# A change to a kernel

A Trainium2 kernel in raw Bass. Each change is traced through the code before it is run; then its result is given, and at the end why.

## The inputs

From the reference program:

~~~python
kernel_name = 'mk_gnn_preln_d2_gnn_r16_6fbc54'
~~~

The reference program's inputs, by name, type and shape:

~~~text
x: float32 [6250, 64]
src: int32 [200000]
dst: int32 [200000]
edge_attr_16: float32 [200000, 16]
L0_gnn_Wl1: float32 [64, 64]
L0_gnn_Wr1: float32 [64, 64]
L0_gnn_a1: float32 [4, 16]
L0_gnn_b1: float32 [64]
L0_gnn_Wl2: float32 [64, 64]
L0_gnn_Wr2: float32 [64, 64]
L0_gnn_a2: float32 [4, 16]
L0_gnn_b2: float32 [64]
L0_gnn_Wl3: float32 [64, 64]
L0_gnn_Wr3: float32 [64, 64]
L0_gnn_a3: float32 [4, 16]
L0_gnn_b3: float32 [64]
L1_gnn_W_edge: float32 [64, 16]
L1_gnn_b_edge: float32 [64]
L1_gnn_W1: float32 [64, 64]
L1_gnn_b1: float32 [64]
L1_gnn_gamma: float32 [64]
L1_gnn_beta: float32 [64]
L1_gnn_W2: float32 [64, 64]
L1_gnn_b2: float32 [64]
~~~

## The kernel

This version passes the check below. Parts that the changes do not touch are left out, as marked.

~~~python
from contextlib import ExitStack
import numpy as np
import concourse.bass as bass
from concourse import mybir
ALU = mybir.AluOpType
ACT = mybir.ActivationFunctionType
# ... lines 7 to 12 stand in the diff
N, C, H, O = 6250, 64, 4, 16
E, KE = 200000, 16
LAYERS = 3
G = 16
# ... lines 17 to 32 stand in the diff
HALF = HO // 2 + 1
V = H * HO
TW = C + H
WW = TW + C
ROW = V + H
# ... lines 38 to 44 left out
def build(nc, t):
    with ExitStack() as ctx:
        def sb(name, shape, dt=F32):
            return ctx.enter_context(nc.sbuf_tensor("sb_" + name, shape, dt))
        def sem(name):
            return ctx.enter_context(nc.semaphore(name))
        def two(name):
            return [sem(f"{name}{k}") for k in range(2)]
        xl_table = nc.dram_tensor("xl_table", (NB, TW), F32, kind="Internal").ap()
        xr_table = nc.dram_tensor("xr_table", (NB, C), F32, kind="Internal").ap()
        marks = nc.dram_tensor("marks", (EP + NB, C), F32, kind="Internal").ap()
        state_rows = nc.dram_tensor("state_rows", (EP + 1 + P, ROW), F32, kind="Internal").ap()
        agg_rows = nc.dram_tensor("agg_rows", (EP + 1 + P, C), F32, kind="Internal").ap()
# ... lines 58 to 72 stand in the diff
        ranks_i = sb("ranks_i", [P, 2, B], I32)
# ... lines 74 to 80 stand in the diff
        dst_before_i = wide[:, B * SR + J:B * SR + 2 * J].bitcast(I32)
# ... lines 82 to 102 stand in the diff
        w_gat = sb("w_gat", [C, LAYERS, WW])
        wa = sb("wa", [C, LAYERS, C])
# ... lines 105 to 137 left out
        xl = sb("xl", [P, 2, G, TW])
# ... lines 139 to 143 left out
        lr = sb("lr", [P, G, C])
        e_in = sb("e_in", [P, 2, H, G1])
# ... lines 146 to 156 stand in the diff
        v_heads = v_turn[:, 0:C, :].rearrange("p (o h) g -> p g h o", h=H)
        v_denom = v_turn[:, C:V, :]
        v_lin = v_in[:, 0:C, :]
        lin_run = s_run[:, 0:C, :]
        zT = wide[0:C, 0:NB]
        uT = wide[0:C, NB:2 * NB]
        pG = ctx.enter_context(nc.psum_tensor("pG", [P, 4, 512], F32))
        pT, pP = pG[:, 0:2, :], pG[:, 2:4, :]
        pB = ctx.enter_context(nc.psum_tensor("pB", [P, 2048], F32))
        xr = pB[:, 0:C * G].rearrange("p (c g) -> p c g", g=G)
        at = C * G
        f_flat = pB[:, at:at + HALF * H * G1]
        f_half = f_flat.rearrange("p (o h g) -> p o h g", h=H, g=G1)
        at += HALF * H * G1
        w_turn = pB[:, at:at + H * G].rearrange("p (h g) -> p h g", h=H)
        a_turn = pB[:, at + H * G:at + H * G + C]
        pE = pB[:, 0:1024]
        same_half = pB[:, C * G:C * G + C // 2 * G1]
# ... lines 175 to 178 left out
        s_zero, s_filled, s_wblk0 = sem("zeros_ready"), sem("tables_zeroed"), sem("w_blk_zeroed")
# ... lines 180 to 189 left out
        s_hT, s_hTc, s_pp, s_xlxr = sem("h_turned"), sem("hT_copied"), sem("xlxr_product"), sem("xlxr_copied")
        s_tab_l, s_tab_r = sem("xl_table_out"), sem("xr_table_out")
# ... lines 192 to 198 stand in the diff
        s_idx, s_mark, s_xl = two("idx_in"), two("mark_in"), two("xl_gathered")
        s_passed = sem("waits_passed")
# ... lines 201 to 208 stand in the diff
        s_rarg, s_rexp, s_rsc, s_rback = sem("run_args"), sem("run_exps"), sem("run_scans"), sem("run_carries_back")
# ... lines 210 to 222 left out
        def chain(eng, signal, base=0):
            count = [0]
            def done(ins):
                count[0] += 1
                ins.then_inc(signal, 1)
            def last():
                eng.wait_ge(signal, base + count[0])
            return done, last, count
        K_TURN, K_ENDS, K_NODE = 5, 11, 4 * GROUPS
        block = ctx.enter_context(nc.Block())
        @block.sync
        def _(sp):
# ... lines 235 to 269 left out
            for k in range(2):
                sp.dma_start(code[k], codes[k, :].partition_broadcast(P)).then_inc(s_code[k], 16)
# ... lines 272 to 278 stand in the diff
                             marks_runs[:, bass.ds(turn * (G * C), G * C)]).then_inc(s_mark[k], 16)
            def load_attr(turn, k):
                sp.dma_start(attr[:, k, :], t["attr_t"][bass.ds(turn, 1)].rearrange("a p q -> (a p) q")).then_inc(s_attr[k], 16)
# ... lines 282 to 288 stand in the diff
                    sp.wait_ge(s_xr, turn_all + 1)
# ... lines 290 to 317 stand in the diff
                    load_code(2 * i + (4 + k), k)
# ... lines 319 to 326 stand in the diff
                    for k in range(2):
                        attention_loads(l * TURNS + 2 * i + k, l * PAIRS + i, 2 * i + (2 + k), k, False, False)
# ... lines 329 to 340 stand in the diff
                    sp.wait_ge(s_pg[1], 2 * i + (LAYERS * TURNS + k + 1))
                    load_hot(2 * i + (2 + k), k)
# ... lines 343 to 345 left out
            for g in range(GROUPS):
                sl = slice(g * GB, (g + 1) * GB)
# ... lines 348 to 351 left out
        def _(pool):
# ... lines 353 to 364 left out
            def turn_gathers(use, k, blocks):
                pool.wait_ge(s_used[k], use)
                pool.wait_ge(s_idx[k], (use + 1) * 16)
                pool.sem_inc(s_passed, 1)
                for j in blocks:
                    gather(xl[:, k, j, :], xl_table, idx[:, k, j:j + 1]).then_inc(s_xl[k], 16)
            with pool.Fori(0, LAYERS) as l:
# ... lines 372 to 388 left out
                pool.sem_inc(s_passed, 1)
# ... lines 390 to 402 stand in the diff
            pool.wait_ge(s_mend, LAYERS + 1)
# ... lines 404 to 413 left out
        def _(pe):
# ... lines 415 to 420 left out
            def pe_gather(copied, q, k):
                pe.wait_ge(s_rows[q], copied)
# ... lines 423 to 432 stand in the diff
                    pe.wait_ge(s_h, l * GROUPS + (g + 1))
                    pe.wait_ge(s_hTc, l * GROUPS + g)
                    pe.sem_inc(s_passed, 1)
                    for i in range(GB):
                        product = pe.transpose(place(pT, i)[0:C, :], h[:, g * GB + i, :], ident[:, :])
# ... lines 438 to 441 left out
                    for i in range(GB):
                        product = pe.matmul(product_place(i), hT[:, i, :], w_gat[:, bass.ds(l, 1), :].rearrange("c a w -> c (a w)"),
                                            start=True, stop=True)
                    product.then_inc(s_pp, 1)
                pe.wait_ge(s_parts, (l + 1) * GROUPS)
# ... lines 447 to 458 stand in the diff
                pe.transpose(pT[0:V, 0, 0:P], fin_s[:, :], ident[:, :])
                pe.transpose(pT[0:V, 0, P:2 * P], fin_m[:].rearrange("p o h -> p (o h)"), ident[:, :]).then_inc(s_finT, 1)
# ... lines 461 to 469 left out
            pe.sem_inc(s_passed, 1)
            with pe.Fori(0, PAIRS) as i:
                for k in range(2):
# ... lines 473 to 480 stand in the diff
                    for q in range(2):
                        product = pe.matmul(pE[:, q * 512:(q + 1) * 512], attr[:, k, q * P:(q + 1) * P], w_blk[:, :],
# ... lines 483 to 502 left out
            for g in range(GROUPS):
# ... lines 504 to 506 left out
                for i in range(GB):
                    b = g * GB + i
                    product = pe.matmul(pT[:, i // 4, (i % 4) * P:(i % 4) * P + C], zT[:, b * P:(b + 1) * P], w2t[:, :],
                                        start=True, stop=True)
                product.then_inc(s_o, 1)
        @block.scalar
        def _(act):
# ... lines 514 to 520 stand in the diff
                act.dma_start(table[ZERO_ROW + 1:ZERO_ROW + 1 + P, :], zeros[:, 0:width]).then_inc(s_filled, 16)
            with act.Fori(0, J * C // (B * C)) as i:
                act.dma_start(marks_runs[:, bass.ds(i * (B * C), B * C)], zeros[:, 0:B * C]).then_inc(s_filled, 16)
            act.wait_ge(s_std, 1)
            act.activation(stat[:, 2, :], stat[:, 1, :], ACT.Sqrt).then_inc(s_std, 1)
            def rows_copied(selected, used, q, k):
                act.wait_ge(s_sel[q], selected)
                act.wait_ge(s_used[k], used)
                lo, hi = SHARES[q]
                copy(xl[:, k, GD + lo:GD + hi, :], pG[:, lo:hi, 0:TW]).then_inc(s_rows[q], 1)
            def turn_masks(turn, k):
                copy(pick_turn[:, k], pick[:, :, bass.ds(turn * GE, GE)]).then_inc(s_mask, 1)
            def spread_same(scanned, turn):
                act.wait_ge(s_xr, scanned)
                copy(same_c[:, :, 1:G], same[:, bass.ds(turn, 1), 2:G1].to_broadcast([P, C, G - 1])).then_inc(s_same, 1)
            def spread_neg(turn):
                copy(neg_h[:, :, :], neg[:, bass.ds(turn, 1), :].to_broadcast([P, H, G1])).then_inc(s_e_carried, 1)
# ... lines 538 to 586 stand in the diff
                    copy(hT[:, 4:GB, :], pT[0:C, 1, 0:3 * P].rearrange("p (i q) -> p i q", i=3)).then_inc(s_hTc, 1)
                    act.wait_ge(s_pp, l * GROUPS + (g + 1))
                    for lo, both in ((0, pG[:, 2, 0:3 * WW]), (3, pG[:, 3, 0:3 * WW]), (6, pB[:, 0:WW])):
                        both = both.rearrange("p (i q) -> p i q", q=WW)
                        n = both.shape[1]
                        copy(XL[:, g * GB + lo:g * GB + lo + n, :], both[:, :, 0:TW])
                        ins = copy(XR[:, g * GB + lo:g * GB + lo + n, :], both[:, :, TW:WW])
                    ins.then_inc(s_xlxr, 1)
                act.wait_ge(s_masks, 1)
                act.wait_ge(s_start, l + 1)
                spread_same(l * TURNS, 0)
# ... lines 598 to 619 stand in the diff
                use = i + LAYERS * PAIRS
                turn = 2 * i + k
                turn_all = 2 * i + (k + LAYERS * TURNS)
                act.wait_ge(s_sel[0], turn_all)
# ... lines 624 to 645 stand in the diff
                copy(zT[:, (g * GB + 4) * P:(g + 1) * GB * P], pT[0:C, 1, 0:3 * P]).then_inc(s_zTc, 1)
                act.wait_ge(s_u, g + 1)
                for half, (lo, n) in enumerate(((0, 4), (4, 3))):
                    ins = act.activation(uT[:, (g * GB + lo) * P:(g * GB + lo + n) * P], pP[0:C, half, 0:n * P],
# ... lines 650 to 662 left out
        def _(dve):
            tt, ts, cp, red = dve.tensor_tensor, dve.tensor_scalar, dve.tensor_copy, dve.tensor_reduce
            def over(ap, n):
                return ap.unsqueeze(len(ap.shape)).to_broadcast(list(ap.shape) + [n])
# ... lines 667 to 669 left out
            def layernorm(dst, src, std_before, done, last):
# ... lines 671 to 676 left out
                ts(stat[:, 1, :], stat[:, 1, :], 1.0 / C, EPS, ALU.mult, ALU.add).then_inc(s_std, 1)
                dve.wait_ge(s_std, std_before + 2)
# ... lines 679 to 685 stand in the diff
            dve.memset(same[:, :, 0:1], 0.0)
# ... lines 687 to 770 left out
            done(tt(ranks_f[:, 3, :], ranks_f[:, 3, :], ranks_f[:, 1, :], ALU.subtract)); last()
            done(tt(ranks_f[:, 3, :], ranks_f[:, 3, :], ranks_f[:, 2, :], ALU.mult)); last()
            tt(first_edge[:, :], ranks_f[:, 1, :], ranks_f[:, 3, :], ALU.add).then_inc(s_index, 1)
# ... lines 774 to 785 stand in the diff
                dve.sem_inc(s_passed, 1)
                dve.wait_ge(s_pg[q], gathered)
                dve.sem_inc(s_passed, 1)
                lo, hi = SHARES[q]
                mask = [pick_turn[:, k, stage, lo:hi] for stage in range(3)]
                rows = pG[:, lo:hi, :]
                dve.copy_predicated(rows[:, :, 0:3 * TW], over(mask[0], 3 * TW), rows[:, :, 4 * TW:7 * TW]).then_inc(s_pick, 1)
                dve.wait_ge(s_pick, selects * 2 + 1)
                dve.sem_inc(s_passed, 1)
                dve.copy_predicated(rows[:, :, 0:2 * TW], over(mask[1], 2 * TW), rows[:, :, 2 * TW:4 * TW]).then_inc(s_pick, 1)
                dve.wait_ge(s_pick, selects * 2 + 2)
# ... lines 797 to 810 stand in the diff
                    dve.wait_ge(s_xr_carried, carried)
                dve.scalar_tensor_tensor(out=xr[:, :, 0], in0=xr_carry[:, :], scalar=same[:, turn, 1:2].rearrange("p a b -> p (a b)"), in1=mark[:, k, 0, :],
                                         op0=ALU.mult, op1=ALU.add).then_inc(s_xr_begun, 1)
                dve.wait_ge(s_xr_begun, turn_all + 1)
# ... lines 815 to 874 stand in the diff
                dve.wait_ge(s_xr_first, (l + 1) * 16)
                cp(xr_carry[:, :], xr_first[:, :]).then_inc(s_start, 1)
# ... lines 877 to 891 stand in the diff
            def run_ends(l):
                done, last, steps = chain(dve, s_ends, l * K_ENDS)
                done(cp(fin_s[:, :], s_run[:, :, G]))
# ... lines 895 to 939 left out
            done, last, steps = chain(dve, s_pro, prologue_steps)
# ... lines 941 to 950 stand in the diff
            def linear_turn(i, k, first=False):
                turn = 2 * i + k
# ... lines 953 to 968 stand in the diff
                dve.sem_inc(s_used[k], 1)
                dve.sem_inc(s_ea_used, 1)
            linear_turn(0, 0, first=True)
            linear_turn(0, 1)
            with dve.Fori(1, PAIRS) as i:
                for k in range(2):
# ... lines 975 to 981 stand in the diff
            dve.tensor_tensor_scan(rs[0:C, 1:P + 1], cont[0:C, :], pT[0:C, 0, 0:P], 0.0, ALU.mult, ALU.add).then_inc(s_rsc, 1)
# ... lines 983 to 985 left out
            for g in range(GROUPS):
                sl = slice(g * GB, (g + 1) * GB)
# ... lines 988 to 1021 left out
    src = np.zeros(EP, np.int32)
# ... lines 1023 to 1030 left out
    data = {
        "x_nodes": x_nodes,
        "src_edges": src.reshape(P, J),
        "dst_edges": dst[1:1 + EP].reshape(P, J),
        "dst_before": dst[0:EP].reshape(P, J),
        "dst_next_run": dst[1 + J::J].reshape(P, 1),
# ... lines 1037 to 1055 left out
    data = {k: np.ascontiguousarray(v) for k, v in data.items()}
# ... lines 1057 to 1061 left out
~~~

## The check

Each version is built for the chip and then run in the instruction-level simulator with its race detector on. The run must end, and the outputs must be finite and agree with the reference within bounds. A version can fail by a data race, a semaphore race, a deadlock, NaN or inf, wrong values, a read of memory that it has not written, or a refusal by the build. The simulator fills memory that was never written with NaN and refuses most reads of bytes that still belong to an earlier tile.

## Change 1, to the kernel above

~~~diff
--- before.py
+++ after.py
@@ -7,6 +7,7 @@
 AX = mybir.AxisListType
 F32 = mybir.dt.float32
 BF16 = mybir.dt.bfloat16
+F32R = mybir.dt.float32r
 I16 = mybir.dt.int16
 I32 = mybir.dt.int32
 P = 128
@@ -17,16 +18,17 @@
 J = 1568
 TURNS = J // G
 PAIRS = TURNS // 2
-SHARES = ((0, 2), (2, 3))
+SHARES = ((0, 2), (2, 4))
 GE = SHARES[-1][1]
 GD = G - GE
-GEL = (3, 3)
 EP = P * J
 B = 49
 NB = P * B
 GB = 7
 GROUPS = B // GB
 EC = GE * P
+HOT = GB * EC
+PARTS = 2
 ROUND = 1.5 * 2.0 ** 23
 G1 = G + 1
 HO = O + 1
@@ -58,15 +60,13 @@
         splitters = nc.dram_tensor("splitters", (SROWS,), I32, kind="Internal").ap()
         ranks = nc.dram_tensor("ranks", (1 + NB,), I32, kind="Internal").ap()
         codes = nc.dram_tensor("codes", (TURNS, EC), I16, kind="Internal").ap()
-        hots = nc.dram_tensor("hots", (TURNS, P, GB * EC), BF16, kind="Internal").ap()
+        hots = nc.dram_tensor("hots", (TURNS, P, HOT), F32, kind="Internal").ap()
         marks_runs = marks[0:EP, :].rearrange("(p j) c -> p (j c)", p=P)
         state_runs = state_rows[0:EP, :].rearrange("(p j) c -> p (j c)", p=P)
         agg_runs = agg_rows[0:EP, :].rearrange("(p j) c -> p (j c)", p=P)
         x = sb("x", [P, B, C])
         h = sb("h", [P, B, C])
-        XL = sb("XL", [P, B, TW])
         XR = sb("XR", [P, B, C])
-        node_rows = sb("node_rows", [P, B, ROW])
         recip = sb("recip", [P, B, H])
         stat = sb("stat", [P, 4, B])
         ranks_f = sb("ranks_f", [P, 4, B])
@@ -74,7 +74,16 @@
         search_row = sb("search_row", [P, B], I32)
         last_edge = sb("last_edge", [P, B], I32)
         first_edge = sb("first_edge", [P, B], I32)
-        wide = sb("wide", [P, 2 * NB + 256])
+        with ExitStack() as early:
+            hot_f = [early.enter_context(nc.sbuf_tensor(f"sb_hot_f{k}", [P, HOT], F32)) for k in range(2)]
+            wide = early.enter_context(nc.sbuf_tensor("sb_wide", [P, 2 * NB + 256], F32))
+        hot = [sb(f"hot{k}", [P, GB, EC], F32R) for k in range(2)]
+        hot_raw = [hot[k][:].rearrange("p m e -> p (m e)").bitcast(F32) for k in range(2)]
+        xl_parts = sb("xl_parts", [P, PARTS, B * TW], F32R)
+        xl_part = [xl_parts[:, k, :] for k in range(PARTS)]
+        sb("wide_rest", [P, 2 * NB + 256 - PARTS * B * TW])
+        node_rows = hot_f[0][:, 0:B * ROW].rearrange("p (b r) -> p b r", b=B)
+        XL = hot_f[1][:, 0:B * TW].rearrange("p (b r) -> p b r", b=B)
         searched = wide[:, 0:B * SR].rearrange("p (b r) -> p b r", b=B)
         searched_i = searched.bitcast(I32)
         dst_i = wide[:, B * SR:B * SR + J].bitcast(I32)
@@ -82,21 +91,19 @@
         split_s = sb("split_s", [P, SROWS // P], I32)
         split_all = XR[:].rearrange("p b c -> p (b c)")[:, 0:SROWS].bitcast(I32)
         split_hit = XR[:].rearrange("p b c -> p (b c)")[:, SROWS:2 * SROWS]
-        part_words = B * TW // 2
-        xl_part = [wide[:, k * part_words:(k + 1) * part_words].bitcast(BF16) for k in range(3)]
-        at = 3 * part_words
-        one_hot = [wide[:, at + k * GB * EC // 2:at + (k + 1) * GB * EC // 2].bitcast(BF16).rearrange("p (m e) -> p m e", m=GB)
-                   for k in range(2)]
-        at += GB * EC
+        at = PARTS * B * TW
+        staged = [wide[:, at + k * HOT // 2:at + (k + 1) * HOT // 2].bitcast(BF16).rearrange("p (m e) -> p m e", m=GB)
+                  for k in range(2)]
+        at += HOT
         code = [wide[:, at + k * EC // 2:at + (k + 1) * EC // 2].bitcast(I16) for k in range(2)]
         at += EC
-        left = wide[:, at:at + 2 * GB * TW].rearrange("p (a n) -> p a n", a=2)
-        at += 2 * GB * TW
+        left = wide[:, at:at + GB * TW]
+        at += GB * TW
         attr = wide[:, at:at + 4 * P].rearrange("p (k e) -> p k e", k=2)
+        assert at + 4 * P <= 2 * NB + 256
         ident = sb("ident", [P, P])
         node_no = sb("node_no", [P, B])
         code_no = sb("code_no", [P, GB])
-        src_r = sb("src_r", [P, 3, TURNS * GE])
         pick = sb("pick", [P, 3, TURNS * GE])
         pick_turn = sb("pick_turn", [P, 2, 3, GE], I32)
         run_no = sb("run_no", [P, 2])
@@ -146,11 +153,13 @@
         m_run = sb("m_run", [P, 2, H, G1])
         wf_arg = sb("wf_arg", [P, 2, H, G])
         v_in = sb("v_in", [P, V, G1])
+        v_g = sb("v_g", [P, G, C])
         s_run = sb("s_run", [P, V, G1])
         turn_out = sb("turn_out", [P, 2, G, ROW])
         pe_src = s[0:TURNS].rearrange("p g c -> p (g c)")[:, 0:EC].bitcast(I32)
         pe_tmp = s[0:TURNS].rearrange("p g c -> p (g c)")[:, EC:2 * EC]
         pe_code = lr[0:TURNS].rearrange("p g c -> p (g c)")[:, 0:EC // 2].bitcast(I16)
+        src_r = turn_out[:].rearrange("p k g r -> p (k g r)")[:, 0:3 * TURNS * GE].rearrange("p (a n) -> p a n", a=3)
         pe_src_r = lr[:].rearrange("p g c -> p (g c)")[:, EC:EC + TURNS * GE].bitcast(I32)
         src_r_flat = src_r[:, 0, :]
         v_turn = v_in[:, :, 1:G1]
@@ -192,7 +201,8 @@
         s_marked, s_xr_first = sem("marks_scattered"), sem("xr_first_in")
         s_start = sem("runs_started")
         s_src, s_code_cut, s_code_out = sem("pe_sources_in"), sem("codes_cut"), sem("codes_out")
-        s_code, s_hot, s_hot_out, s_hot_in = two("code_in"), two("one_hot_built"), two("one_hot_stored"), two("one_hot_in")
+        s_code, s_hot, s_wide = two("code_in"), two("one_hot_built"), two("one_hot_widened")
+        s_hot_out, s_hot_in = two("one_hot_stored"), two("one_hot_in")
         s_pg, s_sel, s_rows = two("pe_gathered"), two("rows_selected"), two("rows_copied")
         s_parts = sem("xl_parts_ready")
         s_part_steps, s_pick, s_mask = sem("dve_part_steps"), sem("dve_pick_steps"), sem("pick_masks_ready")
@@ -201,8 +211,8 @@
         s_xr_carried, s_xr_begun = sem("xr_carried"), sem("xr_begun")
         s_same, s_xrin, s_xr, s_added = sem("same_spread"), sem("xr_row_turned"), sem("xr_scanned"), sem("s_added")
         s_used = two("xl_used")
-        s_args, s_w, s_f = sem("softmax_args_ready"), sem("w_ready"), sem("f_ready")
-        s_e_carried, s_v_carried = sem("max_carried"), sem("sums_carried")
+        s_args, s_w, s_f, s_v = sem("softmax_args_ready"), sem("w_ready"), sem("f_ready"), sem("sums_inputs_ready")
+        s_e_carried = sem("max_carried")
         s_sums, s_out, s_stored = sem("sums_scanned"), sem("turn_out_ready"), two("turn_stored")
         s_turn = sem("dve_turn_steps")
         s_fin, s_finT = sem("run_ends_ready"), sem("run_ends_turned")
@@ -272,7 +282,6 @@
                 sp.dma_start(idx[:, k, :], t["src_edges"][:, k * G:(k + 1) * G]).then_inc(s_idx[k], 16)
             for k in range(2):
                 sp.wait_ge(s_hot[k], 1)
-                sp.dma_start(hots[k], one_hot[k].rearrange("p m e -> p (m e)")).then_inc(s_hot_out[k], 16)
                 sp.dma_start(code[k], codes[2 + k, :].partition_broadcast(P)).then_inc(s_code[k], 16)
             def load_mark(turn, k):
                 sp.dma_start(mark[:, k].rearrange("p g c -> p (g c)"),
@@ -282,7 +291,7 @@
             def load_idx(turn, k):
                 sp.dma_start(idx[:, k, :], t["src_edges"][:, bass.ds(turn * G, G)]).then_inc(s_idx[k], 16)
             def load_hot(turn, k):
-                sp.dma_start(one_hot[k].rearrange("p m e -> p (m e)"),
+                sp.dma_start(hot_raw[k],
                              hots[bass.ds(turn, 1)].rearrange("a p e -> (a p) e")).then_inc(s_hot_in[k], 16)
             def attention_loads(turn_all, use, ahead, k, fresh, last):
                 if not last:
@@ -290,28 +299,42 @@
                     load_mark(ahead, k)
                 sp.wait_ge(s_xl[k], (use + 1) * (16 * GD))
                 load_idx(ahead, k)
-                if fresh and not last:
-                    sp.wait_ge(s_hot[k], use + 2)
-                    sp.dma_start(hots[bass.ds(ahead, 1)].rearrange("a p e -> (a p) e"),
-                                 one_hot[k].rearrange("p m e -> p (m e)")).then_inc(s_hot_out[k], 16)
-                else:
+                if fresh:
+                    if not last:
+                        sp.wait_ge(s_wide[1], turn_all + 3)
+                        sp.sem_inc(s_passed, 1)
+                        store_hot(ahead, k)
+                elif not last:
                     sp.wait_ge(s_pg[1], turn_all + 1)
+                    sp.sem_inc(s_passed, 1)
                     load_hot(ahead, k)
+            def store_hot(turn, k):
+                sp.dma_start(hots[bass.ds(turn, 1)].rearrange("a p e -> (a p) e"), hot_raw[k]).then_inc(s_hot_out[k], 16)
             def load_code(turn, k):
                 sp.dma_start(code[k], codes[bass.ds(turn, 1), :].rearrange("a e -> (a e)").partition_broadcast(P)
                              ).then_inc(s_code[k], 16)
-            def tables_out(l):
+            def tables_out(l, fresh=False):
                 for g in range(GROUPS):
                     sl = slice(g * GB, (g + 1) * GB)
                     sp.wait_ge(s_xlxr, l * GROUPS + (g + 1))
                     sp.dma_start(xl_table.rearrange("(p b) c -> p b c", p=P)[:, sl, :], XL[:, sl, :]).then_inc(s_tab_l, 16)
                     sp.dma_start(xr_table.rearrange("(p b) c -> p b c", p=P)[:, sl, :], XR[:, sl, :]).then_inc(s_tab_r, 16)
+                if not fresh:
+                    load_hot(0, 0)
+                    sp.wait_ge(s_parts, (l + 1) * GROUPS)
+                    sp.sem_inc(s_passed, 1)
+                    sp.wait_ge(s_tab_l, (l + 1) * (16 * GROUPS))
+                    sp.sem_inc(s_passed, 1)
+                    load_hot(1, 1)
                 sp.wait_ge(s_marked, (l + 1) * (16 * B))
                 sp.sem_inc(s_passed, 1)
                 for k in range(2):
                     sp.dma_start(mark[:, k].rearrange("p g c -> p (g c)"),
                                  marks_runs[:, k * (G * C):(k + 1) * (G * C)]).then_inc(s_mark[k], 16)
-            tables_out(0)
+            tables_out(0, fresh=True)
+            for k in range(2):
+                sp.wait_ge(s_wide[1], k + 1)
+                store_hot(k, k)
             with sp.Fori(0, PAIRS - 2) as i:
                 for k in range(2):
                     attention_loads(2 * i + k, i, 2 * i + (2 + k), k, True, False)
@@ -319,8 +342,9 @@
             for k in range(2):
                 attention_loads(TURNS - 4 + k, PAIRS - 2, TURNS - 2 + k, k, True, False)
             for k in range(2):
+                attention_loads(TURNS - 2 + k, PAIRS - 1, k, k, True, True)
+            for k in range(2):
                 sp.wait_ge(s_hot_out[k], 16 * PAIRS)
-                attention_loads(TURNS - 2 + k, PAIRS - 1, k, k, True, True)
             with sp.Fori(1, LAYERS) as l:
                 tables_out(l)
                 with sp.Fori(0, PAIRS - 1) as i:
@@ -329,12 +353,16 @@
                 for k in range(2):
                     attention_loads(l * TURNS + (TURNS - 2 + k), l * PAIRS + (PAIRS - 1), k, k, False, True)
             sp.wait_ge(s_gin, 2)
-            sp.dma_start(xl_table.rearrange("(p b) c -> p (b c)", p=P), XL[:].rearrange("p b c -> p (b c)")).then_inc(s_tab_l, 16)
+            sp.dma_start(xl_table.rearrange("(p b) c -> p (b c)", p=P), XL.rearrange("p b c -> p (b c)")).then_inc(s_tab_l, 16)
             for k in range(2):
                 sp.dma_start(attr[:, k, :], t["attr_t"][k]).then_inc(s_attr[k], 16)
+            load_hot(0, 0)
+            sp.wait_ge(s_parts, (LAYERS + 1) * GROUPS)
+            sp.wait_ge(s_tab_l, 16 * (LAYERS * GROUPS + 1))
+            load_hot(1, 1)
             with sp.Fori(0, PAIRS - 1) as i:
                 for k in range(2):
-                    sp.wait_ge(s_xl[k], (i + 1) * (16 * (G - GEL[k])) + LAYERS * PAIRS * 16 * GD)
+                    sp.wait_ge(s_xl[k], (i + 1) * (16 * GD) + LAYERS * PAIRS * 16 * GD)
                     load_idx(2 * i + (2 + k), k)
                     sp.wait_ge(s_pg[0], 2 * i + (LAYERS * TURNS + k + 1))
                     sp.sem_inc(s_passed, 1)
@@ -390,13 +418,14 @@
                 scatter(state_rows, mend_row[:, 0:1], mend[:, :]).then_inc(s_mended, 16)
                 pool.wait_ge(s_mended, (l + 1) * 16)
                 pool.sem_inc(s_passed, 1)
+                pool.wait_ge(s_hot_out[0], 16 * PAIRS)
                 for g in range(GROUPS):
                     for b in range(g * GB, (g + 1) * GB):
                         gather(node_rows[:, b, :], state_rows, last_edge[:, b:b + 1]).then_inc(s_nrow[g], 16)
             pool.wait_ge(s_tab_l, 16 * (LAYERS * GROUPS + 1))
             with pool.Fori(0, PAIRS) as i:
                 for k in range(2):
-                    turn_gathers(i + LAYERS * PAIRS, k, [j for j in range(G) if not GD <= j < GD + GEL[k]])
+                    turn_gathers(i + LAYERS * PAIRS, k, range(GD))
             pool.wait_ge(s_stored[0], (LAYERS + 1) * (16 * PAIRS))
             pool.wait_ge(s_stored[1], (LAYERS + 1) * (16 * PAIRS))
             gather(local[:, 0:C], agg_rows, run_row[:, 0:1]).then_inc(s_local, 16)
@@ -423,10 +452,10 @@
                 pe.sem_inc(s_passed, 1)
                 for a in range(*SHARES[q]):
                     for m in range(GB):
-                        for part in range(3):
-                            product = pe.matmul(pG[:, a, 0:GB * TW], one_hot[k][:, m, a * P:(a + 1) * P],
+                        for part in range(PARTS):
+                            product = pe.matmul(pG[:, a, 0:GB * TW], hot[k][:, m, a * P:(a + 1) * P],
                                                 xl_part[part][:, m * GB * TW:(m + 1) * GB * TW],
-                                                start=(m == 0 and part == 0), stop=(m == GB - 1 and part == 2))
+                                                start=(m == 0 and part == 0), stop=(m == GB - 1 and part == PARTS - 1))
                 product.then_inc(s_pg[q], 1)
             def attention_layer(l, first):
                 for g in range(GROUPS):
@@ -447,12 +476,13 @@
                 pe.sem_inc(s_passed, 1)
                 with pe.Fori(0, PAIRS) as i:
                     for k in range(2):
-                        if first:
-                            pe.wait_ge(s_hot[k], i + 1)
-                        else:
+                        if not first:
                             pe.wait_ge(s_hot_in[k], (l * PAIRS + i) * 16 - (PAIRS - 1) * 16)
-                        pe.sem_inc(s_passed, 1)
+                            pe.sem_inc(s_passed, 1)
                         for q in range(len(SHARES)):
+                            if first:
+                                pe.wait_ge(s_wide[q], 2 * i + (k + 1))
+                                pe.sem_inc(s_passed, 1)
                             pe_gather(l * TURNS + 2 * i + k, q, k)
                 pe.wait_ge(s_fin, l + 1)
                 pe.sem_inc(s_passed, 1)
@@ -473,8 +503,7 @@
                     pe.wait_ge(s_hot_in[k], i * 16 + ((LAYERS - 1) * PAIRS + 1) * 16)
                     pe.sem_inc(s_passed, 1)
                     pe_gather(2 * i + (LAYERS * TURNS + k), 0, k)
-                    if GEL[k] > 2:
-                        pe_gather(2 * i + (LAYERS * TURNS + k), 1, k)
+                    pe_gather(2 * i + (LAYERS * TURNS + k), 1, k)
                     pe.wait_ge(s_attr[k], (i + 1) * 16)
                     pe.wait_ge(s_ea_used, 2 * i + k)
                     pe.sem_inc(s_passed, 1)
@@ -514,7 +543,7 @@
             def copy(out, in_):
                 return act.activation(out, in_, ACT.Copy)
             act.wait_ge(s_zero, 1)
-            zeros = node_rows[:].rearrange("p b c -> p (b c)")
+            zeros = node_rows.rearrange("p b c -> p (b c)")
             for table in (state_rows, agg_rows):
                 width = table.shape[1]
                 act.dma_start(table[ZERO_ROW:ZERO_ROW + 1, :], zeros[0:1, 0:width]).then_inc(s_filled, 16)
@@ -538,49 +567,79 @@
             def turn_marks(marked, k):
                 act.wait_ge(s_mark[k], marked)
                 copy(xr[:, :, 1:G], mark[:, k, 1:G, :].rearrange("p g c -> p c g")).then_inc(s_xrin, 1)
-            def hand_out(all_done, stored, turn, k, attention):
+            def widen(built, used, k, stored=None):
+                act.wait_ge(s_hot[k], built)
+                if stored is not None:
+                    act.wait_ge(s_hot_out[k], stored)
+                for q, (lo, hi) in enumerate(SHARES):
+                    act.wait_ge(s_pg[q], used)
+                    act.sem_inc(s_passed, 1)
+                    copy(hot[k][:, :, lo * P:hi * P], staged[k][:, :, lo * P:hi * P]).then_inc(s_wide[q], 1)
+            def hand_out_max(stored, k):
+                act.wait_ge(s_stored[k], stored)
+                copy(turn_out[:, k, :, V:ROW], m_run[:, k, :, 1:G1].rearrange("p h g -> p g h"))
+            def hand_out(all_done, turn, k):
+                act.wait_ge(s_sums, all_done)
+                copy(turn_out[:, k, :, 0:V], s_run[:, :, 1:G1].rearrange("p v g -> p g v")).then_inc(s_out, 1)
+                act.wait_ge(s_out, all_done)
+                act.dma_start(state_runs[:, bass.ds(turn * (G * ROW), G * ROW)],
+                              turn_out[:, k].rearrange("p g r -> p (g r)")).then_inc(s_stored[k], 16)
+            def hand_out_linear(all_done, stored, turn, k):
                 act.wait_ge(s_sums, all_done)
                 act.wait_ge(s_stored[k], stored)
-                rows = turn_out[:, k].rearrange("p g r -> p (g r)")
-                if attention:
-                    copy(turn_out[:, k, :, V:ROW], m_run[:, k, :, 1:G1].rearrange("p h g -> p g h"))
-                    copy(turn_out[:, k, :, 0:V], s_run[:, :, 1:G1].rearrange("p v g -> p g v")).then_inc(s_out, 1)
-                    target = state_runs[:, bass.ds(turn * (G * ROW), G * ROW)]
-                else:
-                    rows = rows[:, 0:G * C]
-                    copy(rows.rearrange("p (g c) -> p g c", g=G), lin_run[:, :, 1:G1].rearrange("p c g -> p g c")).then_inc(s_out, 1)
-                    target = agg_runs[:, bass.ds(turn * (G * C), G * C)]
+                rows = turn_out[:, k].rearrange("p g r -> p (g r)")[:, 0:G * C]
+                copy(rows.rearrange("p (g c) -> p g c", g=G), lin_run[:, :, 1:G1].rearrange("p c g -> p g c")).then_inc(s_out, 1)
                 act.wait_ge(s_out, all_done)
-                act.dma_start(target, rows).then_inc(s_stored[k], 16)
-            def attention_turn(l, i, k, first=False, last=False):
+                act.dma_start(agg_runs[:, bass.ds(turn * (G * C), G * C)], rows).then_inc(s_stored[k], 16)
+            def sums_factors():
+                act.activation(v_denom, wf_arg[:, 0], ACT.Exp)
+                return act.activation(f_half[:, :, :, 1:G1], wf_arg[:, 1].unsqueeze(1).to_broadcast([P, HALF, H, G]), ACT.Exp)
+            def sums_carry():
+                copy(v_in[:, :, 0:1], s_run[:, :, G:G1])
+            def attention_turn(l, i, k, first=False, second=False, last=False, fresh=False):
                 use = l * PAIRS + i
                 turn = 2 * i + k
                 turn_all = l * TURNS + 2 * i + k
-                if not last:
-                    spread_same(turn_all + 1, turn + 1)
-                rows_copied(turn_all + 1, use, 1, k)
                 if not first:
-                    hand_out(turn_all, (use + k - 1) * 16, turn - 1, 1 - k, True)
+                    act.wait_ge(s_sums, l * TURNS + (2 * i + (k - 1)))
+                    act.wait_ge(s_used[1 - k], use + k)
+                    act.wait_ge(s_args, turn_all)
+                    if not second:
+                        hand_out_max((use - 1) * 16, k)
+                        sums_carry()
+                    sums_factors().then_inc(s_f, 1)
+                    copy(v_turn[:, 0:C, :].rearrange("p c g -> p g c"), v_g[:].rearrange("p g (h o) -> p g o h", h=H)).then_inc(s_v, 1)
                 if not last:
                     act.wait_ge(s_added, turn_all + 1)
                     copy(xr_carry[:, :].unsqueeze(2), xr[:, :, G - 1:G]).then_inc(s_xr_carried, 1)
-                if not first:
-                    copy(v_in[:, :, 0:1], s_run[:, :, G:G1]).then_inc(s_v_carried, 1)
-                if not last:
                     act.wait_ge(s_xr_carried, l * (TURNS - 1) + turn + 1)
                     act.sem_inc(s_passed, 1)
                     turn_marks((use + k + 1) * 16, 1 - k)
-                act.wait_ge(s_sums, turn_all)
+                    turn_masks(turn + 1, 1 - k)
+                else:
+                    hand_out(l * TURNS + (2 * i + (k - 1)), turn - 2, k)
+                    act.wait_ge(s_sums, turn_all)
+                    sums_carry()
                 act.wait_ge(s_args, turn_all + 1)
-                act.activation(w_turn, wf_arg[:, 0], ACT.Exp)
-                act.activation(f_half[:, :, :, 1:G1], wf_arg[:, 1].unsqueeze(1).to_broadcast([P, HALF, H, G]), ACT.Exp).then_inc(s_w, 1)
-                act.activation(v_denom, wf_arg[:, 0], ACT.Exp).then_inc(s_f, 1)
-                if not last:
+                act.activation(w_turn, wf_arg[:, 0], ACT.Exp).then_inc(s_w, 1)
+                if last:
+                    sums_factors().then_inc(s_v, 1)
+                    act.wait_ge(s_v, turn_all + 1)
+                    act.sem_inc(s_f, 1)
+                else:
+                    spread_same(turn_all + 1, turn + 1)
+                    rows_copied(turn_all + 2, use + k, 0, 1 - k)
                     copy(e_in[:, 0, :, 0:1], m_run[:, k, :, G:G1])
                     spread_neg(turn + 1)
-                    turn_masks(turn + 1, 1 - k)
-                    rows_copied(turn_all + 2, use + k, 0, 1 - k)
-            def attention_layer(l):
+                if not first and not second and not last:
+                    hand_out(l * TURNS + (2 * i + (k - 1)), turn - 2, k)
+                if not last:
+                    if fresh:
+                        widen(i + 2, turn_all + 1, k, stored=(i + 1) * 16)
+                    rows_copied(turn_all + 2, use + k, 1, 1 - k)
+            def attention_layer(l, fresh):
+                if not fresh:
+                    act.wait_ge(s_hot_out[1], 16 * PAIRS)
                 for g in range(GROUPS):
                     act.wait_ge(s_hT, l * GROUPS + (g + 1))
                     copy(hT[:, 0:4, :], pT[0:C, 0, :].rearrange("p (i q) -> p i q", i=4))
@@ -598,22 +657,33 @@
                 spread_neg(0)
                 turn_masks(0, 0)
                 turn_marks((l * PAIRS + 1) * 16, 0)
-                rows_copied(l * TURNS + 1, l * PAIRS, 0, 0)
-                attention_turn(l, 0, 0, first=True)
-                attention_turn(l, 0, 1)
+                if fresh:
+                    act.wait_ge(s_filled, 16 * (4 + J // B))
+                    widen(1, 0, 0)
+                    act.wait_ge(s_parts, GROUPS)
+                    act.wait_ge(s_tab_l, 16 * GROUPS)
+                    widen(1, 0, 1)
+                for q in range(len(SHARES)):
+                    rows_copied(l * TURNS + 1, l * PAIRS, q, 0)
+                attention_turn(l, 0, 0, first=True, fresh=fresh)
+                attention_turn(l, 0, 1, second=True, fresh=fresh)
                 with act.Fori(1, PAIRS - 1) as i:
                     for k in range(2):
-                        attention_turn(l, i, k)
+                        attention_turn(l, i, k, fresh=fresh)
                 attention_turn(l, PAIRS - 1, 0)
                 attention_turn(l, PAIRS - 1, 1, last=True)
-                hand_out((l + 1) * TURNS, (l + 1) * (16 * PAIRS) - 16, TURNS - 1, 1, True)
+                hand_out_max((l + 1) * (16 * PAIRS) - 16, 0)
+                hand_out((l + 1) * TURNS - 1, TURNS - 2, 0)
+                hand_out_max((l + 1) * (16 * PAIRS) - 16, 1)
+                hand_out((l + 1) * TURNS, TURNS - 1, 1)
                 act.wait_ge(s_rarg, l + 1)
                 act.activation(rf[0:V, :], ra[0:V, 0, :], ACT.Exp)
                 act.activation(rt[0:V, :], ra[0:V, 1, :], ACT.Exp).then_inc(s_rexp, 1)
                 act.wait_ge(s_marg, l + 1)
                 act.activation(mw[:, :, :], mw[:, :, :], ACT.Exp).then_inc(s_mexp, 1)
-            with act.Fori(0, LAYERS) as l:
-                attention_layer(l)
+            attention_layer(0, True)
+            with act.Fori(1, LAYERS) as l:
+                attention_layer(l, False)
             act.wait_ge(s_std, 3)
             act.activation(stat[:, 2, :], stat[:, 1, :], ACT.Sqrt).then_inc(s_std, 1)
             def linear_turn(i, k, first=False):
@@ -624,22 +694,21 @@
                 act.wait_ge(s_sel[1], turn_all)
                 turn_masks(turn, k)
                 rows_copied(turn_all + 1, use, 0, k)
-                if GEL[k] > 2:
-                    rows_copied(turn_all + 1, use, 1, k)
+                rows_copied(turn_all + 1, use, 1, k)
                 act.wait_ge(s_sums, turn_all)
                 copy(same_half.rearrange("p (c g) -> p c g", g=G1), same[:, bass.ds(turn, 1), :].to_broadcast([P, C // 2, G1]))
                 copy(v_lin[:, :, 0:1], lin_run[:, :, G:G1]).then_inc(s_same, 1)
                 act.wait_ge(s_lin, turn + 1)
                 act.activation(v_lin[:, :, 1:G1], s[:].rearrange("p g c -> p c g"), ACT.Relu).then_inc(s_lin_relu, 1)
                 if not first:
-                    hand_out(turn_all, (use + k - 1) * 16, turn - 1, 1 - k, False)
+                    hand_out_linear(turn_all, (use + k - 1) * 16, turn - 1, 1 - k)
             act.wait_ge(s_gin, 4)
             linear_turn(0, 0, first=True)
             linear_turn(0, 1)
             with act.Fori(1, PAIRS) as i:
                 for k in range(2):
                     linear_turn(i, k)
-            hand_out((LAYERS + 1) * TURNS, (LAYERS + 1) * (16 * PAIRS) - 16, TURNS - 1, 1, False)
+            hand_out_linear((LAYERS + 1) * TURNS, (LAYERS + 1) * (16 * PAIRS) - 16, TURNS - 1, 1)
             for g in range(GROUPS):
                 act.wait_ge(s_zT, g + 1)
                 copy(zT[:, g * GB * P:(g * GB + 4) * P], pT[0:C, 0, :])
@@ -679,7 +748,7 @@
                 done(dve.reciprocal(stat[:, 3, :], stat[:, 2, :])); last()
                 return dve.scalar_tensor_tensor(out=dst, in0=centred, scalar=0.0, in1=over(stat[:, 3, :], C),
                                                 op0=ALU.max, op1=ALU.mult)
-            dve.memset(node_rows[:], 0.0).then_inc(s_zero, 1)
+            dve.memset(node_rows, 0.0).then_inc(s_zero, 1)
             dve.memset(w_blk[:], 0.0).then_inc(s_wblk0, 1)
             dve.memset(f_flat, 0.0)
             dve.memset(same_c[:, :, 0:1], 0.0)
@@ -774,12 +843,13 @@
             dve.wait_ge(s_index, 1)
             dve.sem_inc(s_masks, 1)
             flat3 = "p a b -> p (a b)"
-            def build_one_hot(built, k):
+            def build_one_hot(built, k, widened=None):
                 dve.wait_ge(s_code[k], (built + 1) * 16)
-                dve.wait_ge(s_hot_out[k], built * 16)
+                if widened is not None:
+                    dve.wait_ge(s_wide[1], widened)
                 dve.sem_inc(s_passed, 1)
                 for m in range(GB):
-                    ins = ts(one_hot[k][:, m, :], code[k], code_no[:, m:m + 1], None, ALU.is_equal)
+                    ins = ts(staged[k][:, m, :], code[k], code_no[:, m:m + 1], None, ALU.is_equal)
                 ins.then_inc(s_hot[k], 1)
             def select_rows(gathered, masked, selects, k, q):
                 dve.wait_ge(s_mask, masked)
@@ -797,14 +867,12 @@
                 dve.sem_inc(s_passed, 1)
                 dve.copy_predicated(rows[:, :, 0:TW], over(mask[2], TW), rows[:, :, TW:2 * TW]).then_inc(s_sel[q], 1)
             def cut_parts(g, base):
-                done, last, steps = chain(dve, s_part_steps, base + g * 4)
+                done, last, steps = chain(dve, s_part_steps, base + g * 2)
                 src = XL[:, g * GB:(g + 1) * GB, :].rearrange("p b c -> p (b c)")
                 sl = slice(g * GB * TW, (g + 1) * GB * TW)
                 done(cp(xl_part[0][:, sl], src)); last()
-                done(tt(left[:, 0, :], src, xl_part[0][:, sl], ALU.subtract)); last()
-                done(cp(xl_part[1][:, sl], left[:, 0, :])); last()
-                done(tt(left[:, 1, :], left[:, 0, :], xl_part[1][:, sl], ALU.subtract)); last()
-                cp(xl_part[2][:, sl], left[:, 1, :]).then_inc(s_parts, 1)
+                done(tt(left, src, xl_part[0][:, sl].bitcast(F32), ALU.subtract)); last()
+                cp(xl_part[1][:, sl], left).then_inc(s_parts, 1)
             def scan_xr(turn_all, turn, k, carried):
                 dve.wait_ge(s_xrin, turn_all + 1)
                 if carried is not None:
@@ -815,60 +883,66 @@
                 dve.wait_ge(s_same, turn_all + 1)
                 xr_flat = xr.rearrange(flat3)
                 dve.tensor_tensor_scan(xr_flat, same_c[:].rearrange(flat3), xr_flat, 0.0, ALU.mult, ALU.add).then_inc(s_xr, 1)
-            def scan_sums(turn_all, carried, attention=True, used=None, k=0):
-                if attention:
-                    dve.wait_ge(s_used[k], used)
-                    dve.wait_ge(s_f, turn_all + 1)
-                    if carried is not None:
-                        dve.wait_ge(s_v_carried, carried)
-                    factors, cuts = f_flat, ((0, HALF * H), (HALF * H, V))
-                else:
-                    factors, cuts = same_half, ((0, C // 2), (C // 2, C))
+            def scan_sums(turn_all, factors, halves):
                 dve.wait_ge(s_out, turn_all)
-                for lo, hi in cuts:
+                for lo, hi in halves:
                     n = (hi - lo) * G1
                     ins = dve.tensor_tensor_scan(s_run[:, lo:hi, :].rearrange(flat3), factors[:, 0:n],
                                                  v_in[:, lo:hi, :].rearrange(flat3), 0.0, ALU.mult, ALU.add)
                 ins.then_inc(s_sums, 1)
-            def attention_turn(l, i, k, first=False, second=False, last_turn=False, build=False):
+            def attention_sums(turn_all):
+                dve.wait_ge(s_v, turn_all + 1)
+                scan_sums(turn_all, f_flat, ((0, HALF * H), (HALF * H, V)))
+            def linear_sums(turn_all):
+                scan_sums(turn_all, same_half, ((0, C // 2), (C // 2, C)))
+            def attention_turn(l, i, k, first=False, last_turn=False, build=False):
                 use = l * PAIRS + i
                 turn = 2 * i + k
                 turn_all = l * TURNS + 2 * i + k
                 before = l * TURNS + (2 * i + (k - 1))
-                carried = None if second else l * (TURNS - 1) + (2 * i + (k - 1))
                 done, last, steps = chain(dve, s_turn, turn_all * K_TURN)
-                select_rows(turn_all + 1, turn_all + 1, turn_all * 2 + 1, k, 1)
-                if not first:
-                    scan_sums(before, carried, used=use + k, k=1 - k)
-                if build:
-                    build_one_hot(i + 1, k)
                 dve.wait_ge(s_xr, turn_all + 1)
                 for q in range(len(SHARES)):
                     dve.wait_ge(s_rows[q], turn_all + 1)
                 dve.wait_ge(s_xl[k], (use + 1) * (16 * GD))
                 tt(s[:], xl[:, k, :, 0:C], xr.rearrange("p c g -> p g c"), ALU.add).then_inc(s_added, 1)
                 dve.wait_ge(s_added, turn_all + 1)
+                dve.wait_ge(s_f, turn_all)
                 done(dve.scalar_tensor_tensor(out=lr[:], in0=s[:], scalar=0.0, in1=blocks(a_turn, G), op0=ALU.max, op1=ALU.mult)); last()
                 e_turn = e_in[:, 0, :, 1:G1]
                 done(red(e_turn.rearrange("p h g -> p g h"), lr[:].rearrange("p g (h o) -> p g h o", h=H), AX.X, ALU.add)); last()
+                if last_turn:
+                    attention_sums(before)
                 done(tt(e_turn, e_turn, xl[:, k, :, C:TW].rearrange("p g h -> p h g"), ALU.add)); last()
                 dve.wait_ge(s_e_carried, turn_all + 1)
                 done(dve.tensor_tensor_scan(m_run[:, k].rearrange(flat3), neg_h[:].rearrange(flat3), e_in[:, 0].rearrange(flat3),
                                             0.0, ALU.add, ALU.max)); last()
                 done(tt(e_in[:, 1, :, 1:G1], m_run[:, k, :, 0:G], neg_h[:, :, 1:G1], ALU.add)); last()
                 tt(wf_arg[:], e_in[:, :, :, 1:G1], blocks(m_run[:, k, :, 1:G1], 2), ALU.subtract).then_inc(s_args, 1)
-                if not last_turn:
+                xl_heads = xl[:, k, :, 0:C].rearrange("p g (h o) -> p g h o", h=H)
+                weights = over(w_turn.rearrange("p h g -> p g h"), O)
+                if last_turn:
+                    dve.wait_ge(s_v, turn_all + 1)
+                    dve.wait_ge(s_sums, turn_all)
+                    tt(v_heads, xl_heads, weights, ALU.mult).then_inc(s_used[k], 1)
+                    dve.wait_ge(s_used[k], use + 1)
+                    attention_sums(turn_all)
+                else:
+                    select_rows(turn_all + 2, turn_all + 2, turn_all * 2 + 2, 1 - k, 0)
+                    dve.wait_ge(s_w, turn_all + 1)
+                    dve.wait_ge(s_v, turn_all)
+                    tt(v_g[:].rearrange("p g (h o) -> p g h o", h=H), xl_heads, weights, ALU.mult).then_inc(s_used[k], 1)
+                    if build:
+                        build_one_hot(i + 1, k, turn_all + 1)
                     scan_xr(turn_all + 1, bass.ds(turn + 1, 1), 1 - k, l * (TURNS - 1) + turn + 1)
-                    select_rows(turn_all + 2, turn_all + 2, turn_all * 2 + 2, 1 - k, 0)
-                dve.wait_ge(s_w, turn_all + 1)
-                dve.wait_ge(s_sums, turn_all)
-                tt(v_heads, xl[:, k, :, 0:C].rearrange("p g (h o) -> p g h o", h=H), over(w_turn.rearrange("p h g -> p g h"), O),
-                   ALU.mult).then_inc(s_used[k], 1)
+                    select_rows(turn_all + 2, turn_all + 2, turn_all * 2 + 3, 1 - k, 1)
+                    if not first:
+                        attention_sums(before)
                 assert steps[0] == K_TURN, steps[0]
             def attention_layer(l, build):
                 for g in range(GROUPS):
                     dve.wait_ge(s_xlxr, l * GROUPS + (g + 1))
-                    cut_parts(g, l * (4 * GROUPS))
+                    cut_parts(g, l * (2 * GROUPS))
                 ts(a_turn, a_all[:, bass.ds(l * C, C)], 1.0 - SLOPE, None, ALU.mult)
                 dve.memset(e_in[:, 0, :, 0:1], NEG)
                 dve.memset(v_in[:, :, 0:1], 0.0)
@@ -877,15 +951,15 @@
                 dve.wait_ge(s_start, l + 1)
                 dve.sem_inc(s_passed, 1)
                 scan_xr(l * TURNS, slice(0, 1), 0, None)
-                select_rows(l * TURNS + 1, l * TURNS + 1, l * (2 * TURNS), 0, 0)
+                for q in range(len(SHARES)):
+                    select_rows(l * TURNS + 1, l * TURNS + 1, l * (2 * TURNS) + q, 0, q)
                 attention_turn(l, 0, 0, first=True, build=build)
-                attention_turn(l, 0, 1, second=True, build=build)
+                attention_turn(l, 0, 1, build=build)
                 with dve.Fori(1, PAIRS - 1) as i:
                     for k in range(2):
                         attention_turn(l, i, k, build=build)
                 attention_turn(l, PAIRS - 1, 0)
                 attention_turn(l, PAIRS - 1, 1, last_turn=True)
-                scan_sums(l * TURNS + (TURNS - 1), (l + 1) * (TURNS - 1), used=(l + 1) * PAIRS, k=1)
                 dve.wait_ge(s_sums, (l + 1) * TURNS)
                 dve.sem_inc(s_passed, 1)
                 run_ends(l)
@@ -941,10 +1015,11 @@
             done(tt(x[:], x[:], h[:], ALU.add)); last()
             layernorm(h[:], x[:], 2, done, last).then_inc(s_gin, 1)
             dve.wait_ge(s_gin, 1)
+            dve.memset(XL[:, :, C:TW], 0.0)
             tt(XL[:, :, 0:C], h[:], blocks(be_all[:, :], B), ALU.add).then_inc(s_gin, 1)
             dve.wait_ge(s_gin, 2)
             for g in range(GROUPS):
-                cut_parts(g, LAYERS * 4 * GROUPS)
+                cut_parts(g, LAYERS * 2 * GROUPS)
             tt(x[:], x[:], blocks(b2_all[:, :], B), ALU.add).then_inc(s_gin, 1)
             dve.memset(s_run[:], 0.0).then_inc(s_gin, 1)
             dve.wait_ge(s_gin, 4)
@@ -953,16 +1028,14 @@
                 turn_all = 2 * i + (k + LAYERS * TURNS)
                 selects = 4 * i + (2 * k + 2 * LAYERS * TURNS)
                 select_rows(turn_all + 1, turn_all + 1, selects, k, 0)
-                if GEL[k] > 2:
-                    select_rows(turn_all + 1, turn_all + 1, selects + 1, k, 1)
+                select_rows(turn_all + 1, turn_all + 1, selects + 1, k, 1)
                 if not first:
                     dve.wait_ge(s_lin_relu, turn)
                     dve.wait_ge(s_same, turn_all)
-                    scan_sums(2 * i + (LAYERS * TURNS + k - 1), None, attention=False)
+                    linear_sums(2 * i + (LAYERS * TURNS + k - 1))
                 dve.wait_ge(s_rows[0], turn_all + 1)
-                if GEL[k] > 2:
-                    dve.wait_ge(s_rows[1], turn_all + 1)
-                dve.wait_ge(s_xl[k], (i + 1) * (16 * (G - GEL[k])) + LAYERS * PAIRS * 16 * GD)
+                dve.wait_ge(s_rows[1], turn_all + 1)
+                dve.wait_ge(s_xl[k], (i + 1) * (16 * GD) + LAYERS * PAIRS * 16 * GD)
                 dve.wait_ge(s_ea[k], i + 1)
                 tt(s[:], xl[:, k, :, 0:C], pE.rearrange("p (g c) -> p g c", g=G), ALU.add).then_inc(s_lin, 1)
                 dve.wait_ge(s_lin, turn + 1)
@@ -975,7 +1048,7 @@
                     linear_turn(i, k)
             dve.wait_ge(s_lin_relu, TURNS)
             dve.wait_ge(s_same, (LAYERS + 1) * TURNS)
-            scan_sums((LAYERS + 1) * TURNS - 1, None, attention=False)
+            linear_sums((LAYERS + 1) * TURNS - 1)
             dve.wait_ge(s_sums, (LAYERS + 1) * TURNS)
             cp(fin_s[:, 0:C], lin_run[:, :, G]).then_inc(s_fin, 1)
             dve.wait_ge(s_finT, LAYERS + 1)
~~~

### Trace

1. The diff in order.
 - Constants: SHARES ((0,2),(2,4)), so GE=4, GD=12, EC=512, HOT=3584, PARTS=2; GEL dropped.
 - `hots` becomes F32.
 - XL and node_rows move into `hot_f`, freed early and overlaid by `hot` (F32R), `xl_parts` and `wide_rest`.
 - `staged`, `code`, `left`, `attr` move inside `wide`; `v_g` is new; src_r moves into turn_out.
 - Semaphores: s_wide[2] and s_v added, s_v_carried dropped.
 - SP: stores and loads of hot. Pool: a wait on s_hot_out[0], and range(GD).
 - PE: F32R operands, two parts, wait on s_wide.
 - ACT: `widen`, hand-out two turns late, factors one turn late.
 - DVE: two-part cut, reordered turn, sums one turn late, last turn special.

2. Overlay. hot_f0 and hot_f1 take 3584*4 = 14336 B each, wide 12800*4 = 51200 B. The second set is 14336, 14336, 2*3332*4 = 26656, then 6136*4 = 24544; the last two sum to 51200. So hot[k] lies on hot_f[k] and xl_parts on wide[0:6664]. node_rows needs 49*72 = 3528 and XL 49*68 = 3332, both under 3584. In wide: staged 6664–10248, code to 10760, left to 11236, attr to 11748, under 12800. Net growth is about 28672+4096+1176 minus 13328+14112+3528, some 3 KB; the full total cannot be formed. pe_src_r ends at 904 of 1024; src_r takes 1176 of 2304.

3. Is node_rows overwritten early? `zeros` feeds 4 + 32 DMAs; `act.wait_ge(s_filled, 16 * (4 + J // B))` is 36*16, before widen(1,0,0). Pool's gathers into node_rows wait `s_hot_out[0], 16 * PAIRS`, and follow the merge, hence PE's last gather. In layer 1, `load_hot(0, 0)` follows all seven s_xlxr, which come from h, which comes from node_rows. Closed, apart from the unprinted readers of node_rows.

4. Is XL overwritten early? widen(1,0,1) waits s_parts 7 and s_tab_l 112; load_hot(1,1) waits the same for its layer. ACT's next XL write waits s_hot_out[1] 784. The final memset of XL follows layer 2 through s_pg. The two XL readers behind `s_parts` and `s_tab_l` are covered.

5. Hot counts. Widened: 2 + 2*48 = 98. Stores per k: 1 + 47 + 1 = 49, matching 16*PAIRS. Loads: PE asks (49+0-48)*16 = 16 at layer 1 trip 0, and 50*16 at layer 2; each layer gives 1 + 48. The final phase asks 99*16. All agree.

6. Could `code[k]` be overwritten before the build reads it, now that SP's wait on s_hot is gone? SP waits s_wide[1] ≥ turn_all+3, which widen raises after s_hot[k] ≥ i+2, so that build has finished. staged[k] is rebuilt after s_wide[1] ≥ turn_all+1. hot[k] is rewritten after s_pg[q] ≥ turn_all+1 and the stored count.

7. Turn 0 by hand. DVE: s_added=1, s_f≥0, s_args=1, select q0 (s_mask 2, s_pg[0] 2), s_w 1, v_g, s_used[0]=1, build (s_wide[1]≥1, s_code 32), scan_xr, select q1. ACT: carry, marks, masks, s_args 1, s_w=1, spread_same, rows q0, e_in carry, neg, widen(2,1,0,16), rows q1. PE's turn 1 needs s_wide 2 and s_rows 1, both present. SP gives s_hot_out[0]=16 after s_wide[1]≥1. No circle.

8. A middle turn t. ACT waits s_sums t-1, s_used, s_args t; copies m_run[k] (turn t-2) and the carry; writes f, v_denom, s_f=t; turns v_g, s_v=t. DVE waits s_f≥t before it can overwrite m_run or wf_arg, and s_v≥t before v_g. hand_out stores turn t-2, s_out=t-1; DVE's sums of t-1 wait s_out t-1 and s_v t. hand_out needs only sums from DVE's turn t-1, so it does not wait on the same turn.

9. Last turn 97. ACT: s_f=97, s_v=97, hand_out of 95 makes s_out=96. DVE sums of 96 need s_v 97 and s_out 96, giving s_sums=97. ACT carries, waits s_args 98, sets s_w, s_v=98, s_f=98. DVE's last sums need s_out 97, which the post-loop hand_out of turn 96 gives after s_sums 97. Then turn 97 goes out. s_out ends at 98 per layer, as do s_f, s_v, s_w and s_e_carried.

10. PSUM banks. f_flat spans 1024–1636 and w_turn and a_turn 1636–1764, so pB banks 2 and 3 are shared by ACT and DVE. The Trainium skill on PSUM says any two engines on one bank and quadrant collide, even at different addresses. ACT's f write waits for s_used (w_turn read finished) and s_sums; DVE reads a_turn only after s_f; ACT writes w_turn after s_args; DVE's sums of t-1 come after s_w. In pG, q0 holds banks 0–1 and q1 banks 2–3, each passing PE, DVE, ACT by s_pg, s_sel, s_rows. No two meet.

11. Operands. The matmul has F32R on both sides, 476 columns in one bank. DMAs use `hot_raw`, the F32 view, so no cast is asked of SP's queue. `copy(v_turn ... "p c g -> p g c", v_g ... "p g o h")` pairs [P,16,64] with [P,16,16,4]: same count and order (c = o*4+h); the Trainium skill does not say that shapes must match. DMA-loaded F32R bytes were rounded by ACT's copy, and zeros and ones are exact. Two parts leave at most a small residual.

12. Selects: per layer q runs 2*turn+q, 196 in all; the first two use l*196+q. cut_parts: two chained steps, base l*14. Linear phase: GD=12 in Pool, SP and DVE alike. The memset of XL[:, :, C:TW] precedes the add that raises s_gin on the same engine.

13. Left open: prologue lines that use wide where `code` now lies, and total space. The riskiest new access is ACT's f write into the banks from which DVE reads w_turn; `act.wait_ge(s_used[1 - k], use + k)` closes it. The forecast is a pass, with a build refusal over the F32R or copy shape as the main doubt.

Verdict before the run: it passes the check (chance of passing: 72 in 100).

### Result

The version passed the check. It also gave the right result on a Trainium2 chip.

## Why change 1 passed

A near version read memory that it had not written, or went out of bounds:

~~~text
RuntimeError: Attempt to read data for sbuf tensor sb_hot_f1 (id: 17) accessed memory that's potentially conflicting with
  - sb_hot1 (line 50, 
~~~

From that version to this one:

~~~diff
--- before.py
+++ after.py
@@ -1016,4 +1016,5 @@
             layernorm(h[:], x[:], 2, done, last).then_inc(s_gin, 1)
             dve.wait_ge(s_gin, 1)
+            dve.memset(XL[:, :, C:TW], 0.0)
             tt(XL[:, :, 0:C], h[:], blocks(be_all[:, :], B), ALU.add).then_inc(s_gin, 1)
             dve.wait_ge(s_gin, 2)
~~~

The change moves `XL` onto `hot_f[1]`, whose bytes `hot[1]` takes over later. Before, `XL` was its own tensor, so columns `C:TW` kept the last layer's values.

In each attention layer ACT's `copy(XL[...], both[:, :, 0:TW])` rewrites all 68 columns, in layers 1 and 2 after `hot[1]` has been in use. The final phase does not: `tt(XL[:, :, 0:C], ...)` writes columns 0 to 63 only. Two reads, both after `s_gin` reaches 2, take all 68: `cut_parts` through `XL[:, g * GB:(g + 1) * GB, :]`, and the SP store of `XL` into `xl_table`. Columns 64 to 67 would still belong to `hot[1]`, last filled by `load_hot`.

`dve.memset(XL[:, :, C:TW], 0.0)` gives those four columns back to `XL`. It stands before the add that raises `s_gin`. The next `load_hot(1, 1)` comes only after `s_parts` 28 and `s_tab_l` 16 * 22 = 352, so neither read is overtaken.

The near version lacks only this memset. Its message names `sb_hot_f1` in conflict with `sb_hot1`. It does not print the reader: likely `cut_parts` or that store. The deciding rule, that most reads of bytes that still belong to another tensor are refused until those bytes are rewritten under the new name, comes from the check and the message.

The trace in hindsight. Step 12 decided it: it saw that the memset of `XL[:, :, C:TW]` stands before the add that raises `s_gin`. It did not say why the memset is needed: the add writes 64 of 68 columns, and `cut_parts` and the table store read all 68. Step 4 covered the opposite hazard, `XL` being overwritten before its readers finish. Step 13 named a PSUM write as the riskiest access, where the near run points to this overlay.

The result settles the open doubts: space, the F32R operands, and the copy with differently shaped views all build. The prologue's use of `wide` and the node-row readers rested on left-out lines; the run found no fault there.

To carry over. When a buffer is moved onto memory shared with another tensor, compare each read's full column range with what was written under its own name since the other tensor last used the bytes. A phase that rewrites only part of a row is the place to look.
